# A change to a kernel

A Trainium2 kernel in raw Bass. Each change is traced through the code before it is run; then its result is given, and at the end why.

## The inputs

From the reference program:

~~~python
kernel_name = 'mk_dlrm_tower_d1_rec_r8_c8d6f2'
~~~

The reference program's inputs, by name, type and shape:

~~~text
r_gnn_feature: float32 [1024, 128]
ids: int32 [1024, 33]
tbl_0: float32 [1250, 128]
tbl_1: float32 [1000, 128]
tbl_2: float32 [125000, 128]
tbl_3: float32 [1250, 128]
tbl_4: float32 [1000, 128]
tbl_5: float32 [1250, 128]
tbl_6: float32 [1000, 128]
tbl_7: float32 [1000, 128]
tbl_8: float32 [12500, 128]
tbl_9: float32 [1000, 128]
tbl_10: float32 [1250, 128]
tbl_11: float32 [1000, 128]
tbl_12: float32 [1250, 128]
tbl_13: float32 [1250, 128]
tbl_14: float32 [1250, 128]
tbl_15: float32 [1000, 128]
tbl_16: float32 [1250, 128]
tbl_17: float32 [1250, 128]
tbl_18: float32 [12500, 128]
tbl_19: float32 [1000, 128]
tbl_20: float32 [1250, 128]
tbl_21: float32 [1000, 128]
tbl_22: float32 [1000, 128]
tbl_23: float32 [12500, 128]
tbl_24: float32 [1250, 128]
tbl_25: float32 [1250, 128]
tbl_26: float32 [12500, 128]
tbl_27: float32 [12500, 128]
tbl_28: float32 [1000, 128]
tbl_29: float32 [1000, 128]
tbl_30: float32 [1000, 128]
tbl_31: float32 [12500, 128]
tbl_32: float32 [12500, 128]
W_top1: float32 [384, 512]
b_top1: float32 [512]
W_top2: float32 [512, 256]
b_top2: float32 [256]
W_top3: float32 [256, 1]
L0_rec_attn_W: float32 [128, 128]
L0_rec_attn_b: float32 [128]
~~~

## The kernel

This version passes the check below. Parts that the changes do not touch are left out, as marked.

~~~python
import concourse.bass as bass
from concourse import mybir
from contextlib import ExitStack
BATCH, FIELDS, DIM, GNN = 1024, 33, 128, 128
VOCAB = [1250, 1000, 125000, 1250, 1000, 1250, 1000, 1000, 12500, 1000, 1250, 1000, 1250, 1250, 1250, 1000, 1250,
         1250, 12500, 1000, 1250, 1000, 1000, 12500, 1250, 1250, 12500, 12500, 1000, 1000, 1000, 12500, 12500]
HIDDEN1, HIDDEN2 = 512, 256
def dlrm_tower_kernel(nc, gnn_t, ids, tables, w_top1, b_top1, w_top2, b_top2, w_top3, attn_w_t, attn_b, out):
    fp32, fp32r, int32, uint32 = mybir.dt.float32, mybir.dt.float32r, mybir.dt.int32, mybir.dt.uint32
    ALU, ACT, AX = mybir.AluOpType, mybir.ActivationFunctionType, mybir.AxisListType
    P = 128
    TILES = BATCH // P
    SHIFTS = (FIELDS - 1) // 2
    PAIRS = SHIFTS * FIELDS
    HALF = PAIRS // 2
    WRAPPED = FIELDS + SHIFTS
    GROUPS, QUADS = 4, P // 4
    ITERS = QUADS // 2
    ROWS = 2 * GROUPS
    UNITS = ROWS // 2
    FINAL = 16
    FSTEPS = P // FINAL
    CHUNK = FINAL // 2
    EVEN = FIELDS + 1
    PARTS = 3 * FIELDS
    TGROUPS = (FIELDS + 3) // 4
    SPLIT = UNITS - 1
    LOW_PART_STEPS = 3
    LOW_FIELDS = FIELDS // LOW_PART_STEPS
    STEP_SLOTS = 8
    U_WEIGHTS, U_FINAL, U_NEXT = 2, 3, 3 + FSTEPS
    GATHERS = FIELDS // U_NEXT
    assert GATHERS * U_NEXT == FIELDS and U_NEXT + 2 + LOW_PART_STEPS == ITERS and U_FINAL == 3
    low_scratch = nc.dram_tensor("low_scratch", (BATCH, FIELDS, DIM), fp32).ap()
    raw_scratch = nc.dram_tensor("raw_scratch", (BATCH, FIELDS, DIM), fp32).ap()
    with ExitStack() as ctx:
        def sb(name, shape, dt=fp32):
            return ctx.enter_context(nc.sbuf_tensor(name, shape, dt))
        def sem(name):
            return ctx.enter_context(nc.semaphore(name))
# ... lines 41 to 44 left out
        inner = sb("inner", [P, UNITS, 2, PAIRS])
        inner_high = sb("inner_high", [P, SPLIT, 2, PAIRS], fp32r)
        inner_low = sb("inner_low", [P, SPLIT, 2, PAIRS], fp32r)
        fm = sb("fm", [P, 2, GROUPS, PAIRS])
        gnn = sb("gnn", [P, BATCH])
        gnn_col = sb("gnn_col", [P, 2, GROUPS, QUADS])
# ... lines 51 to 53 left out
        weights_t = sb("weights_t", [P, EVEN, P], fp32r)
        field_parts = sb("field_parts", [P, 2, CHUNK, DIM], fp32r)
        weighted = sb("weighted", [P, FINAL, FIELDS])
        attn_out = sb("attn_out", [P, BATCH])
        ident = sb("ident", [P, P])
        attn_w = sb("attn_w", [P, GNN])
# ... lines 60 to 62 left out
        w1 = sb("w1", [P, 3, HIDDEN1])
        w2 = sb("w2", [P, HIDDEN1 // P, HIDDEN2])
        w3 = sb("w3", [P, HIDDEN2 // P])
        b1 = sb("b1", [P, HIDDEN1 // P])
        b2 = sb("b2", [P, HIDDEN2 // P])
        neg_max = sb("neg_max", [P, 2])
        total = sb("total", [P, 2])
        result = sb("result", [1, BATCH])
        h1 = fields[:, :, :, :].rearrange("p a b f -> p (a b f)")[:, 0:4 * BATCH].rearrange("p (m b) -> p m b", m=4)
        h2 = rows[:, :, :].rearrange("p f d -> p (f d)")[:, 0:2 * BATCH].rearrange("p (m b) -> p m b", m=2)
        main_psum = ctx.enter_context(nc.psum_tensor("main_psum", [P, 2, 2, 512], fp32))
        scores_psum = ctx.enter_context(nc.psum_tensor("scores_psum", [P, 2, 512], fp32))
        side_psum = ctx.enter_context(nc.psum_tensor("side_psum", [P, 2, 512], fp32))
# ... lines 76 to 81 left out
        LOW_STORES = (2 * 16, 16)
        parts_loaded = [sem(f"parts_loaded{c}") for c in range(2)]
# ... lines 84 to 88 left out
        full_ready = sem("full_ready")
        staged = sem("staged")
        high_made = sem("high_made")
        split_ready = sem("split_ready")
        attn_w_split = sem("attn_w_split")
        main_done = sem("main_done")
        relu_done = sem("relu_done")
        gnn_col_cleared = sem("gnn_col_cleared")
        gnn_col_ready = sem("gnn_col_ready")
        scored = sem("scored")
# ... lines 99 to 104 left out
        weights_copied = sem("weights_copied")
        final_filled = sem("final_filled")
        final_multiplied = sem("final_multiplied")
        final_summed = sem("final_summed")
        ONE = 1
# ... lines 110 to 115 left out
        layer_filled = sem("layer_filled")
        layer_copied = sem("layer_copied")
        waits_passed = sem("waits_passed")
        SOFTMAX_STEPS = 4
        TOWER_COLUMNS = [slice(0, BATCH // 2), slice(BATCH // 2, BATCH - P), slice(BATCH - P, BATCH)]
        TOWER_BANKS = (HIDDEN1 + HIDDEN2) // P + 1
        step_banks = (side_psum, scores_psum)
        def last_slot(slot):
            if slot < 2:
                return field_parts[:, slot, :, :]
            buffer, at = ((inner_high, slot - 2) if slot < 5 else (inner_low, slot - 5))
            flat = buffer[:, :, :, :].rearrange("p u r q -> p (u r q)")
            return flat[:, CHUNK * DIM * at:CHUNK * DIM * (at + 1)].rearrange("p (b d) -> p b d", d=DIM)
        def wait(eng, semaphore, value):
            if not isinstance(value, int) or value > 0:
                eng.wait_ge(semaphore, value)
        def wait_apart(eng, *waits):
            for semaphore, value in waits:
                eng.wait_ge(semaphore, value)
                eng.sem_inc(waits_passed, 1)
        block = ctx.enter_context(nc.Block())
        @block.sync
        def _(sp):
# ... lines 139 to 158 left out
            def tile(T, has_prev, has_next):
                if has_next:
                    load_index(T + 1)
                if has_prev:
                    load_parts(T - 1)
                if has_next:
                    store_rows(T + 1)
# ... lines 166 to 179 left out
            T = TILES - 1
# ... lines 181 to 185 left out
            for chunk in range(2 * FSTEPS):
# ... lines 187 to 189 left out
                for part, source in enumerate((raw_scratch, low_scratch, raw_scratch)):
                    src = source[P * T + CHUNK * chunk:P * T + CHUNK * (chunk + 1), :, :]
                    dst = last_slot(slot)[part * FIELDS:(part + 1) * FIELDS, :, :].bitcast(fp32)
                    sp.dma_start(dst, src.rearrange("b j d -> j b d")).then_inc(last_parts_loaded[slot], 16)
            sp.wait_ge(layer_copied, TOWER_BANKS * len(TOWER_COLUMNS))
            sp.dma_start(out.rearrange("b o -> o b"), result[:, :]).then_inc(stored, 16)
            sp.wait_ge(stored, 16)
        @block.gpsimd
        def _(pool):
            def gather(T, f):
# ... lines 200 to 204 left out
                nc.gpsimd.indirect_dma_start(
                    out=rows[:, f, :], out_offset=None, in_=tables[f],
                    in_offset=bass.IndirectOffsetOnAxis(ap=index[:, f:f + 1], axis=0)).then_inc(gathered, 16)
            def set_column(T, u, s, first=False):
                t = 2 * u + s
                before = QUADS - 2 + s if first else t - 2
                if not first or s == 0 and not (isinstance(T, int) and T == 0):
                    wait_apart(pool, (scored, ITERS * T + (0 if first else u)))
                nc.gpsimd.tensor_copy(gnn_col[:, s, :, bass.ds(before, 1)].rearrange("p g o -> p (g o)"),
                                      zeros[:, :]).then_inc(gnn_col_cleared, 1)
                nc.gpsimd.tensor_copy(gnn_col[:, s, :, bass.ds(t, 1)].rearrange("p g o -> p (g o)"),
                                      gnn[:, bass.ts(T, P)].rearrange("p (g t) -> p g t", g=GROUPS)
                                      [:, :, bass.ds(t, 1)].rearrange("p g o -> p (g o)")).then_inc(gnn_col_ready, 1)
            def tile(T, has_next):
                for u in range(U_NEXT):
                    for s in range(2):
                        set_column(T, u, s, u == 0)
                    if has_next:
                        for f in range(GATHERS * u, GATHERS * (u + 1)):
                            gather(T + 1, f)
                with pool.Fori(U_NEXT, ITERS) as u:
                    for s in range(2):
                        set_column(T, u, s)
            for f in range(FIELDS):
# ... lines 229 to 241 left out
        def _(dve):
            def wrap_fields(T):
                dve.wait_ge(fields_copied, TGROUPS * (T + 1))
                f = fields[:, bass.ds(T % 2, 1), :, :].rearrange("p o b f -> p (o b) f")
                nc.vector.tensor_copy(f[:, :, FIELDS:WRAPPED], f[:, :, 0:SHIFTS]).then_inc(fields_wrapped, 1)
                dve.wait_ge(fields_wrapped, T + 1)
            def product(T, u, n):
                t = 2 * u + n // 2
                it = ITERS * T + u
                if not (isinstance(it, int) and it == 0):
                    if n == 0:
                        dve.wait_ge(main_done, ROWS * (it - 1) + 2)
                    else:
                        dve.wait_ge(split_ready, SPLIT * (it - 1) + n)
                start = (T % 2) * (P * WRAPPED) + (GROUPS // 2 * (n % 2) * QUADS + t) * WRAPPED
                row = 2 * P * WRAPPED
                left = bass.AP(fields, start, [[row, P], [QUADS * WRAPPED, 2], [0, SHIFTS], [1, FIELDS]])
                right = bass.AP(fields, start + 1, [[row, P], [QUADS * WRAPPED, 2], [1, SHIFTS], [1, FIELDS]])
                nc.vector.tensor_tensor(inner[:, n, :, :].rearrange("p r (k i) -> p r k i", k=SHIFTS), left, right,
                                        ALU.mult).then_inc(staged if n else full_ready, 1)
            def remainder(T, u, n):
                it = ITERS * T + u
                dve.wait_ge(high_made, SPLIT * it + n)
                nc.vector.tensor_tensor(inner_low[:, n - 1, :, :], inner[:, n, :, :],
                                        inner_high[:, n - 1, :, :].bitcast(fp32), ALU.subtract).then_inc(split_ready, 1)
            def iteration(T, u, after=None, between=()):
                steps = dict(enumerate(between))
                product(T, u, 0)
                for n in range(1, UNITS):
                    if steps.get(n - 1):
                        steps[n - 1]()
                    remainder(T, u, n)
                    if after:
                        product(*after, n)
            def make_low(T, third):
                n = LOW_PART_STEPS * T + third
                part = rows[:, LOW_FIELDS * third:LOW_FIELDS * (third + 1), :]
                to = low[:, third % 2, :, :]
                wait(dve, low_stored[third % 2], LOW_STORES[third % 2] * T + (16 if third == 2 else 0))
                nc.vector.tensor_scalar(to.bitcast(uint32), part.bitcast(uint32), 0xFFFFF000, None,
                                        ALU.bitwise_and).then_inc(low_masked, 1)
                dve.wait_ge(low_masked, n + 1)
                nc.vector.tensor_tensor(to, part, to, ALU.subtract).then_inc(low_made, 1)
            square = weights[:, 0:FIELDS * WRAPPED].rearrange("p (i j) -> p i j", j=WRAPPED)
            def softmax_max(T):
                dve.wait_ge(scored, ITERS * (T + 1))
                nc.vector.tensor_reduce(neg_max[:, 0:1], scores_psum[:, :, 0:HALF], AX.XY, ALU.max).then_inc(max_ready, 1)
                dve.wait_ge(max_ready, T + 1)
                nc.vector.tensor_scalar(neg_max[:, 1:2], neg_max[:, 0:1], -1.0, None, ALU.mult).then_inc(neg_max_ready, 1)
            def softmax_norm(T):
                dve.wait_ge(exp_done, T + 1)
# ... lines 293 to 308 left out
            def final(T, k, banks=side_psum):
                step = FSTEPS * T + k
                dve.wait_ge(final_filled, step + 1 + ONE)
                dve.wait_ge(final_summed, step + ONE)
                f = fields[:, bass.ds(T % 2, 1), bass.ds(FINAL * k, FINAL), 0:FIELDS].rearrange(
                    "p o (c b) f -> p (o c) b f", c=2)
                nc.vector.tensor_tensor(
                    weighted[:, :, :].rearrange("p (c b) f -> p c b f", c=2),
                    banks[:, :, 0:CHUNK * EVEN].rearrange("p c (b f) -> p c b f", f=EVEN)[:, :, :, 0:FIELDS],
                    f, ALU.mult).then_inc(final_multiplied, 1)
                dve.wait_ge(final_multiplied, step + 1 + ONE)
                nc.vector.tensor_reduce(attn_out[:, bass.ds(P * T + FINAL * k, FINAL)], weighted[:, :, :], AX.X,
                                        ALU.add).then_inc(final_summed, 1)
            def tile(T, has_prev, has_next):
# ... lines 323 to 328 left out
                    iteration(T, 1, (T, 2))
                    iteration(T, 2, (T, 3))
                iteration(T, U_FINAL, (T, U_FINAL + 1))
                with dve.Fori(U_FINAL + 1, U_NEXT + 1) as u:
                    iteration(T, u, (T, u + 1),
                              (None, None, lambda: final(T - 1, u - (U_FINAL + 1))) if has_prev else ())
                if has_prev:
                    wait_apart(dve, (weights_filled, TGROUPS * T))
                if has_next:
                    wait_apart(dve, (gathered, 16 * FIELDS * (T + 2)))
                for third in range(LOW_PART_STEPS):
                    u = U_NEXT + 1 + third
                    iteration(T, u, (T, u + 1), (lambda: make_low(T + 1, third),) if has_next else ())
                if has_next:
                    iteration(T, ITERS - 1, (T + 1, 0), (lambda: wrap_fields(T + 1),))
                else:
                    iteration(T, ITERS - 1)
            dve.sem_inc(final_multiplied, ONE)
            dve.sem_inc(final_summed, ONE)
            nc.vector.memset(weights[:, :], 0.0)
            nc.vector.memset(weights_t[:, :, :].bitcast(fp32), 0.0).then_inc(buffers_cleared, 1)
            dve.wait_ge(consts_loaded, 48)
            nc.vector.tensor_copy(attn_w_high[:, :], attn_w[:, :]).then_inc(attn_w_split, 1)
# ... lines 352 to 357 left out
            for third in range(LOW_PART_STEPS):
                make_low(0, third)
            wrap_fields(0)
            for n in range(1, UNITS):
                product(0, 0, n)
            tile(0, False, True)
            with dve.Fori(1, TILES - 1) as T:
# ... lines 365 to 373 left out
        def _(act):
            def relu(T, u, b):
                n = P * T + ROWS * u + b
                s, g = b // GROUPS, b % GROUPS
                act.wait_ge(main_done, n + 1)
                if b == 0:
                    wait(act, scored, ITERS * T + u)
                nc.scalar.activation(fm[:, s, g, :].rearrange("p (c h) -> p c h", c=2), main_psum[:, b % 2, :, 0:HALF],
                                     ACT.Relu, bias=attn_bias[:, 0:1]).then_inc(relu_done, 1)
            def exponentials(T):
                act.wait_ge(neg_max_ready, T + 1)
                at = weights[:, :].rearrange("p (i w) -> p w i", w=WRAPPED + 1)[:, 1:1 + SHIFTS, :]
                nc.scalar.activation(at.rearrange("p (c k) i -> p c k i", c=2),
                                     scores_psum[:, :, 0:HALF].rearrange("p c (k i) -> p c k i", i=FIELDS),
                                     ACT.Exp, bias=neg_max[:, 1:2], accum_out=total[:, 0:1]).then_inc(exp_done, 1)
# ... lines 389 to 394 left out
            def copy_fields(T, m):
# ... lines 396 to 398 left out
                nc.scalar.activation(f, side_psum[:, m % 2, 0:n * P].rearrange("p (f b) -> p f b", b=P),
                                     ACT.Copy).then_inc(fields_copied, 1)
            def high(T, u, n):
                it = ITERS * T + u
                act.wait_ge(staged, SPLIT * it + n)
                if not (isinstance(it, int) and it == 0):
                    act.wait_ge(main_done, ROWS * (it - 1) + 2 * (n + 1))
                nc.scalar.activation(inner_high[:, n - 1, :, :], inner[:, n, :, :], ACT.Copy).then_inc(high_made, 1)
            def iteration(T, u, after=None, also=None):
                for b in range(ROWS):
                    relu(T, u, b)
                    if after and b % 2 == 1 and b // 2 >= 1:
                        high(*after, b // 2)
                    if also:
                        also(b)
                if also:
                    also(ROWS)
            def tile(T, has_prev, has_next):
                def after_scores(b):
                    if b == GROUPS:
                        exponentials(T - 1)
                iteration(T, 0, (T, 1), after_scores if has_prev else None)
                iteration(T, 1, (T, 2))
                iteration(T, U_WEIGHTS, (T, U_WEIGHTS + 1), (lambda m: copy_weights(T - 1, m)) if has_prev else None)
                with act.Fori(U_FINAL, U_NEXT) as u:
                    iteration(T, u, (T, u + 1))
                if has_prev:
                    act.wait_ge(final_multiplied, FSTEPS * T + ONE)
                iteration(T, U_NEXT, (T, U_NEXT + 1), (lambda m: copy_fields(T + 1, m)) if has_next else None)
                with act.Fori(U_NEXT + 1, ITERS - 1) as u:
                    iteration(T, u, (T, u + 1))
                iteration(T, ITERS - 1, (T + 1, 0) if has_next else None)
            def tower(part, bank):
                cols = TOWER_COLUMNS[part]
                width = cols.stop - cols.start
                jobs = [(h1[:, m, cols], b1[:, m:m + 1]) for m in range(HIDDEN1 // P)]
                jobs += [(h2[:, m, cols], b2[:, m:m + 1]) for m in range(HIDDEN2 // P)]
                for to, bias in jobs:
                    act.wait_ge(layer_filled, bank + 1)
                    nc.scalar.activation(to, main_psum[:, bank % 2, 0, 0:width], ACT.Relu,
                                         bias=bias).then_inc(layer_copied, 1)
                    bank += 1
                act.wait_ge(layer_filled, bank + 1)
                nc.scalar.activation(result[0:1, cols], main_psum[0:1, bank % 2, 0, 0:width],
                                     ACT.Copy).then_inc(layer_copied, 1)
                return bank + 1
            for m in range(TGROUPS):
                copy_fields(0, m)
            act.wait_ge(consts_loaded, 48)
            act.wait_ge(buffers_cleared, 1)
            for n in range(1, UNITS):
                high(0, 0, n)
            tile(0, False, True)
            with act.Fori(1, TILES - 1) as T:
                tile(T, True, True)
            tile(TILES - 1, True, False)
            exponentials(TILES - 1)
            act.wait_ge(tower_loaded, 80)
            bank = tower(0, 0)
            for m in range(TGROUPS):
                copy_weights(TILES - 1, m)
            bank = tower(1, bank)
            tower(2, bank)
        @block.tensor
        def _(pe):
            def main(T, u, b):
                n = P * T + ROWS * u + b
                unit, row = b // 2, b % 2
                if row == 0:
                    it = ITERS * T + u
                    if unit == 0:
                        pe.wait_ge(full_ready, it + 1)
                    else:
                        pe.wait_ge(split_ready, SPLIT * it + unit)
                wait(pe, relu_done, n - 1)
                for c in range(2):
                    half = slice(c * HALF, (c + 1) * HALF)
                    if unit == 0:
                        passes = [(attn_w, inner[:, 0, row, half])]
                    else:
                        high, low_ = inner_high[:, unit - 1, row, half], inner_low[:, unit - 1, row, half]
                        passes = [(attn_w_high, high), (attn_w_low, high), (attn_w_high, low_)]
                    for i, (w, x) in enumerate(passes):
                        last = nc.tensor.matmul(main_psum[:, b % 2, c, 0:HALF], w[:, :], x, start=i == 0,
                                                stop=i == len(passes) - 1)
                last.then_inc(main_done, 1)
            def score(T, u, start=False, stop=False):
                it = ITERS * T + u
                pe.wait_ge(relu_done, ROWS * (it + 1))
                pe.wait_ge(gnn_col_ready, 2 * (it + 1))
                if start:
                    wait(pe, exp_done, T)
                for s in range(2):
                    for c in range(2):
                        for g in range(GROUPS):
                            last = nc.tensor.matmul(
                                scores_psum[QUADS * g:QUADS * (g + 1), c, 0:HALF], gnn_col[:, s, g, :],
                                fm[:, s, g, c * HALF:(c + 1) * HALF], start=start and s == 0, stop=stop and s == 1)
                last.then_inc(scored, 1)
            def transpose_weights(T, m):
                if m == 0:
                    pe.wait_ge(parts_ready, T + 1)
                    pe.wait_ge(fields_copied, TGROUPS * (TILES if isinstance(T, int) else T + 2))
                elif m >= 2:
                    pe.wait_ge(weights_copied, TGROUPS * T + m - 1)
                for i in range(4 * m, min(4 * m + 4, FIELDS)):
                    last = nc.tensor.transpose(side_psum[0:PARTS, m % 2, (i - 4 * m) * P:(i - 4 * m + 1) * P],
                                               weight_parts[:, i, :].bitcast(fp32), ident[:, :])
                last.then_inc(weights_filled, 1)
            def transpose_fields(T, m):
                if m == 0:
                    pe.wait_ge(gathered, 16 * FIELDS * (T + 1))
                    if not (isinstance(T, int) and T <= 1):
                        pe.wait_ge(final_multiplied, FSTEPS * (T - 1) + ONE)
                    else:
                        wait(pe, fields_copied, TGROUPS * T)
                elif m >= 2:
                    pe.wait_ge(fields_copied, TGROUPS * T + m - 1)
                for f in range(4 * m, min(4 * m + 4, FIELDS)):
                    last = nc.tensor.transpose(side_psum[:, m % 2, (f - 4 * m) * P:(f - 4 * m + 1) * P],
                                               rows[:, f, :], ident[:, :])
                last.then_inc(fields_filled, 1)
            def final(T, k):
                step = FSTEPS * T + k
                pe.wait_ge(weights_copied, TGROUPS * (T + 1))
                pe.wait_ge(final_multiplied, step + ONE)
                for c in range(2):
                    pe.wait_ge(parts_loaded[c], 48 * (step + 1))
                    for b in range(CHUNK):
                        at = weights_t[0:PARTS, :, bass.ds(FINAL * k + CHUNK * c + b, 1)].rearrange("p i o -> p (i o)")
                        last = nc.tensor.matmul(side_psum[:, c, EVEN * b:EVEN * (b + 1)],
                                                field_parts[0:PARTS, c, b, :], at, start=True, stop=True)
                last.then_inc(final_filled, 1)
            def last_final(k):
                step = FSTEPS * (TILES - 1) + k
                pe.wait_ge(final_multiplied, step - 1 + ONE)
                for c in range(2):
                    chunk = 2 * k + c
                    pe.wait_ge(last_parts_loaded[chunk % STEP_SLOTS], 48 * (chunk // STEP_SLOTS + 1))
                    for b in range(CHUNK):
                        last = nc.tensor.matmul(step_banks[k % 2][:, c, EVEN * b:EVEN * (b + 1)],
                                                last_slot(chunk % STEP_SLOTS)[0:PARTS, b, :],
                                                weights_t[0:PARTS, :, CHUNK * chunk + b], start=True, stop=True)
                last.then_inc(final_filled, 1)
            def iteration(T, u, also=None, step=None):
                for b in range(ROWS):
                    main(T, u, b)
                    if b == 0:
                        score(T, u - 1, start=isinstance(u, int) and u == 1)
                    if also:
                        also(b)
                    if b == GROUPS and step is not None:
                        final(T - 1, step)
                if also:
                    also(ROWS)
            def tile(T, has_prev, has_next):
                for b in range(ROWS):
                    main(T, 0, b)
                    if b == 0 and has_prev:
                        score(T - 1, ITERS - 1, stop=True)
                iteration(T, 1)
                iteration(T, U_WEIGHTS, (lambda m: transpose_weights(T - 1, m)) if has_prev else None)
                with pe.Fori(U_FINAL, U_NEXT) as u:
                    iteration(T, u, step=u - U_FINAL if has_prev else None)
                iteration(T, U_NEXT, (lambda m: transpose_fields(T + 1, m)) if has_next else None)
                with pe.Fori(U_NEXT + 1, ITERS) as u:
                    iteration(T, u)
            pe.sem_inc(final_filled, ONE)
            pe.wait_ge(ident_made, 1)
            for m in range(TGROUPS):
# ... lines 569 to 572 left out
            with pe.Fori(1, TILES - 1) as T:
                tile(T, True, True)
            tile(TILES - 1, True, False)
            score(TILES - 1, ITERS - 1, stop=True)
            def tower(part, bank):
                cols = TOWER_COLUMNS[part]
                width = cols.stop - cols.start
                layers = [[(w1[:, 0, m * P:(m + 1) * P], gnn[:, cols]), (w1[:, 1, m * P:(m + 1) * P], attn_out[:, cols])]
                          for m in range(HIDDEN1 // P)]
                layers += [[(w2[:, k, m * P:(m + 1) * P], h1[:, k, cols]) for k in range(HIDDEN1 // P)]
                           for m in range(HIDDEN2 // P)]
                layers += [[(w3[:, k:k + 1], h2[:, k, cols]) for k in range(HIDDEN2 // P)]]
                for job, terms in enumerate(layers):
                    if job in (HIDDEN1 // P, HIDDEN1 // P + HIDDEN2 // P):
                        pe.wait_ge(layer_copied, bank)
                    else:
                        wait(pe, layer_copied, bank - 1)
                    outputs = 1 if job == len(layers) - 1 else P
                    for i, (w, x) in enumerate(terms):
                        last = nc.tensor.matmul(main_psum[0:outputs, bank % 2, 0, 0:width], w, x, start=i == 0,
                                                stop=i == len(terms) - 1)
                    last.then_inc(layer_filled, 1)
                    bank += 1
                return bank
            pe.wait_ge(tower_loaded, 80)
            pe.wait_ge(w1_summed, 1)
            pe.wait_ge(relu_done, BATCH)
            pe.wait_ge(final_summed, FSTEPS * (TILES - 1) + ONE)
            bank = tower(0, 0)
            for m in range(TGROUPS):
                transpose_weights(TILES - 1, m)
            pe.wait_ge(weights_copied, TGROUPS * TILES)
            for k in range(FSTEPS // 2):
                last_final(k)
            bank = tower(1, bank)
            for k in range(FSTEPS // 2, FSTEPS):
                last_final(k)
            pe.wait_ge(final_summed, FSTEPS * TILES + ONE)
            tower(2, bank)
def kernel(**inputs):
    import numpy as np
    import concourse.bacc as bacc
# ... lines 615 to 617 left out
    def dram(name, array):
        array = np.ascontiguousarray(array)
        arrays[name] = array
        return nc.dram_tensor(name, array.shape, mybir.dt.from_np(array.dtype), kind="ExternalInput").ap()
    def columns(vector):
        return np.asarray(vector).reshape(-1, 128).T
    out = nc.dram_tensor("out", (BATCH, 1), mybir.dt.float32, kind="ExternalOutput").ap()
# ... lines 625 to 640 left out
~~~

## The check

Each version is built for the chip and then run in the instruction-level simulator with its race detector on. The run must end, and the outputs must be finite and agree with the reference within bounds. A version can fail by a data race, a semaphore race, a deadlock, NaN or inf, wrong values, a read of memory that it has not written, or a refusal by the build. The simulator fills memory that was never written with NaN and refuses most reads of bytes that still belong to an earlier tile.

## Change 1, to the kernel above

~~~diff
--- before.py
+++ after.py
@@ -28,9 +28,15 @@
     LOW_PART_STEPS = 3
     LOW_FIELDS = FIELDS // LOW_PART_STEPS
     STEP_SLOTS = 8
-    U_WEIGHTS, U_FINAL, U_NEXT = 2, 3, 3 + FSTEPS
-    GATHERS = FIELDS // U_NEXT
-    assert GATHERS * U_NEXT == FIELDS and U_NEXT + 2 + LOW_PART_STEPS == ITERS and U_FINAL == 3
+    U_WEIGHTS, U_FINAL, U_NEXT = 2, 3, 12
+    U_LOOKUPS = 11
+    GATHERS = FIELDS // U_LOOKUPS
+    SPLIT = UNITS // 2
+    FULL = UNITS - SPLIT
+    LOW_PART_STEPS = 3
+    LOW_FIELDS = FIELDS // LOW_PART_STEPS
+    STEP_SLOTS = 6
+    assert GATHERS * U_LOOKUPS == FIELDS and U_NEXT + 1 + LOW_PART_STEPS == ITERS and U_FINAL + FSTEPS < U_NEXT
     low_scratch = nc.dram_tensor("low_scratch", (BATCH, FIELDS, DIM), fp32).ap()
     raw_scratch = nc.dram_tensor("raw_scratch", (BATCH, FIELDS, DIM), fp32).ap()
     with ExitStack() as ctx:
@@ -118,12 +124,15 @@
         waits_passed = sem("waits_passed")
         SOFTMAX_STEPS = 4
         TOWER_COLUMNS = [slice(0, BATCH // 2), slice(BATCH // 2, BATCH - P), slice(BATCH - P, BATCH)]
-        TOWER_BANKS = (HIDDEN1 + HIDDEN2) // P + 1
+        TOWER_JOBS = [(cols, layer, m) for cols in TOWER_COLUMNS
+                      for layer, outputs in enumerate((HIDDEN1 // P, HIDDEN2 // P, 1)) for m in range(outputs)]
+        TOWER_LAST = len(TOWER_JOBS) * 2 // 3
+        TOWER_EARLY = HIDDEN1 // P
         step_banks = (side_psum, scores_psum)
         def last_slot(slot):
             if slot < 2:
                 return field_parts[:, slot, :, :]
-            buffer, at = ((inner_high, slot - 2) if slot < 5 else (inner_low, slot - 5))
+            buffer, at = ((inner_high, slot - 2) if slot < 4 else (inner_low, slot - 4))
             flat = buffer[:, :, :, :].rearrange("p u r q -> p (u r q)")
             return flat[:, CHUNK * DIM * at:CHUNK * DIM * (at + 1)].rearrange("p (b d) -> p b d", d=DIM)
         def wait(eng, semaphore, value):
@@ -191,7 +200,7 @@
                     src = source[P * T + CHUNK * chunk:P * T + CHUNK * (chunk + 1), :, :]
                     dst = last_slot(slot)[part * FIELDS:(part + 1) * FIELDS, :, :].bitcast(fp32)
                     sp.dma_start(dst, src.rearrange("b j d -> j b d")).then_inc(last_parts_loaded[slot], 16)
-            sp.wait_ge(layer_copied, TOWER_BANKS * len(TOWER_COLUMNS))
+            sp.wait_ge(layer_copied, len(TOWER_JOBS))
             sp.dma_start(out.rearrange("b o -> o b"), result[:, :]).then_inc(stored, 16)
             sp.wait_ge(stored, 16)
         @block.gpsimd
@@ -208,21 +217,21 @@
             def set_column(T, u, s, first=False):
                 t = 2 * u + s
                 before = QUADS - 2 + s if first else t - 2
-                if not first or s == 0 and not (isinstance(T, int) and T == 0):
-                    wait_apart(pool, (scored, ITERS * T + (0 if first else u)))
+                if not first or not (isinstance(T, int) and T == 0):
+                    wait_apart(pool, (scored, 2 * (ITERS * T + u) + s - 1))
                 nc.gpsimd.tensor_copy(gnn_col[:, s, :, bass.ds(before, 1)].rearrange("p g o -> p (g o)"),
                                       zeros[:, :]).then_inc(gnn_col_cleared, 1)
                 nc.gpsimd.tensor_copy(gnn_col[:, s, :, bass.ds(t, 1)].rearrange("p g o -> p (g o)"),
                                       gnn[:, bass.ts(T, P)].rearrange("p (g t) -> p g t", g=GROUPS)
                                       [:, :, bass.ds(t, 1)].rearrange("p g o -> p (g o)")).then_inc(gnn_col_ready, 1)
             def tile(T, has_next):
-                for u in range(U_NEXT):
+                for u in range(U_LOOKUPS):
                     for s in range(2):
                         set_column(T, u, s, u == 0)
                     if has_next:
                         for f in range(GATHERS * u, GATHERS * (u + 1)):
                             gather(T + 1, f)
-                with pool.Fori(U_NEXT, ITERS) as u:
+                with pool.Fori(U_LOOKUPS, ITERS) as u:
                     for s in range(2):
                         set_column(T, u, s)
             for f in range(FIELDS):
@@ -249,30 +258,32 @@
                 t = 2 * u + n // 2
                 it = ITERS * T + u
                 if not (isinstance(it, int) and it == 0):
-                    if n == 0:
-                        dve.wait_ge(main_done, ROWS * (it - 1) + 2)
+                    if n % 2 == 0:
+                        dve.wait_ge(main_done, ROWS * (it - 1) + 2 * (n + 1))
                     else:
-                        dve.wait_ge(split_ready, SPLIT * (it - 1) + n)
+                        dve.wait_ge(split_ready, SPLIT * (it - 1) + n // 2 + 1)
                 start = (T % 2) * (P * WRAPPED) + (GROUPS // 2 * (n % 2) * QUADS + t) * WRAPPED
                 row = 2 * P * WRAPPED
                 left = bass.AP(fields, start, [[row, P], [QUADS * WRAPPED, 2], [0, SHIFTS], [1, FIELDS]])
                 right = bass.AP(fields, start + 1, [[row, P], [QUADS * WRAPPED, 2], [1, SHIFTS], [1, FIELDS]])
                 nc.vector.tensor_tensor(inner[:, n, :, :].rearrange("p r (k i) -> p r k i", k=SHIFTS), left, right,
-                                        ALU.mult).then_inc(staged if n else full_ready, 1)
+                                        ALU.mult).then_inc(staged if n % 2 else full_ready, 1)
             def remainder(T, u, n):
                 it = ITERS * T + u
-                dve.wait_ge(high_made, SPLIT * it + n)
-                nc.vector.tensor_tensor(inner_low[:, n - 1, :, :], inner[:, n, :, :],
-                                        inner_high[:, n - 1, :, :].bitcast(fp32), ALU.subtract).then_inc(split_ready, 1)
+                dve.wait_ge(high_made, SPLIT * it + n // 2 + 1)
+                nc.vector.tensor_tensor(inner_low[:, n // 2, :, :], inner[:, n, :, :],
+                                        inner_high[:, n // 2, :, :].bitcast(fp32), ALU.subtract).then_inc(split_ready, 1)
             def iteration(T, u, after=None, between=()):
                 steps = dict(enumerate(between))
-                product(T, u, 0)
-                for n in range(1, UNITS):
-                    if steps.get(n - 1):
-                        steps[n - 1]()
-                    remainder(T, u, n)
-                    if after:
-                        product(*after, n)
+                for n in range(UNITS):
+                    if n % 2 == 0:
+                        product(T, u, n)
+                    else:
+                        remainder(T, u, n)
+                        if after:
+                            product(*after, n)
+                    if steps.get(n):
+                        steps[n]()
             def make_low(T, third):
                 n = LOW_PART_STEPS * T + third
                 part = rows[:, LOW_FIELDS * third:LOW_FIELDS * (third + 1), :]
@@ -284,7 +295,7 @@
                 nc.vector.tensor_tensor(to, part, to, ALU.subtract).then_inc(low_made, 1)
             square = weights[:, 0:FIELDS * WRAPPED].rearrange("p (i j) -> p i j", j=WRAPPED)
             def softmax_max(T):
-                dve.wait_ge(scored, ITERS * (T + 1))
+                dve.wait_ge(scored, QUADS * (T + 1))
                 nc.vector.tensor_reduce(neg_max[:, 0:1], scores_psum[:, :, 0:HALF], AX.XY, ALU.max).then_inc(max_ready, 1)
                 dve.wait_ge(max_ready, T + 1)
                 nc.vector.tensor_scalar(neg_max[:, 1:2], neg_max[:, 0:1], -1.0, None, ALU.mult).then_inc(neg_max_ready, 1)
@@ -329,20 +340,22 @@
                     iteration(T, 1, (T, 2))
                     iteration(T, 2, (T, 3))
                 iteration(T, U_FINAL, (T, U_FINAL + 1))
-                with dve.Fori(U_FINAL + 1, U_NEXT + 1) as u:
-                    iteration(T, u, (T, u + 1),
-                              (None, None, lambda: final(T - 1, u - (U_FINAL + 1))) if has_prev else ())
+                iteration(T, U_FINAL + 1, (T, U_FINAL + 2))
+                with dve.Fori(U_FINAL + 2, U_NEXT + 1) as u:
+                    iteration(T, u, (T, u + 1), (lambda: final(T - 1, u - (U_FINAL + 2)),) if has_prev else ())
                 if has_prev:
                     wait_apart(dve, (weights_filled, TGROUPS * T))
                 if has_next:
                     wait_apart(dve, (gathered, 16 * FIELDS * (T + 2)))
                 for third in range(LOW_PART_STEPS):
                     u = U_NEXT + 1 + third
-                    iteration(T, u, (T, u + 1), (lambda: make_low(T + 1, third),) if has_next else ())
-                if has_next:
-                    iteration(T, ITERS - 1, (T + 1, 0), (lambda: wrap_fields(T + 1),))
-                else:
-                    iteration(T, ITERS - 1)
+                    low_step = lambda: make_low(T + 1, third)
+                    if u < ITERS - 1:
+                        iteration(T, u, (T, u + 1), (low_step,) if has_next else ())
+                    elif has_next:
+                        iteration(T, u, (T + 1, 0), (lambda: wrap_fields(T + 1), None, low_step))
+                    else:
+                        iteration(T, u)
             dve.sem_inc(final_multiplied, ONE)
             dve.sem_inc(final_summed, ONE)
             nc.vector.memset(weights[:, :], 0.0)
@@ -358,7 +371,7 @@
             for third in range(LOW_PART_STEPS):
                 make_low(0, third)
             wrap_fields(0)
-            for n in range(1, UNITS):
+            for n in (1, 3):
                 product(0, 0, n)
             tile(0, False, True)
             with dve.Fori(1, TILES - 1) as T:
@@ -376,8 +389,8 @@
                 n = P * T + ROWS * u + b
                 s, g = b // GROUPS, b % GROUPS
                 act.wait_ge(main_done, n + 1)
-                if b == 0:
-                    wait(act, scored, ITERS * T + u)
+                if g == 0:
+                    wait(act, scored, 2 * (ITERS * T + u) + s - 1)
                 nc.scalar.activation(fm[:, s, g, :].rearrange("p (c h) -> p c h", c=2), main_psum[:, b % 2, :, 0:HALF],
                                      ACT.Relu, bias=attn_bias[:, 0:1]).then_inc(relu_done, 1)
             def exponentials(T):
@@ -400,14 +413,14 @@
                                      ACT.Copy).then_inc(fields_copied, 1)
             def high(T, u, n):
                 it = ITERS * T + u
-                act.wait_ge(staged, SPLIT * it + n)
+                act.wait_ge(staged, SPLIT * it + n // 2 + 1)
                 if not (isinstance(it, int) and it == 0):
                     act.wait_ge(main_done, ROWS * (it - 1) + 2 * (n + 1))
-                nc.scalar.activation(inner_high[:, n - 1, :, :], inner[:, n, :, :], ACT.Copy).then_inc(high_made, 1)
+                nc.scalar.activation(inner_high[:, n // 2, :, :], inner[:, n, :, :], ACT.Copy).then_inc(high_made, 1)
             def iteration(T, u, after=None, also=None):
                 for b in range(ROWS):
                     relu(T, u, b)
-                    if after and b % 2 == 1 and b // 2 >= 1:
+                    if after and b % 4 == 3:
                         high(*after, b // 2)
                     if also:
                         also(b)
@@ -428,25 +441,22 @@
                 with act.Fori(U_NEXT + 1, ITERS - 1) as u:
                     iteration(T, u, (T, u + 1))
                 iteration(T, ITERS - 1, (T + 1, 0) if has_next else None)
-            def tower(part, bank):
-                cols = TOWER_COLUMNS[part]
+            def tower(job):
+                cols, layer, m = TOWER_JOBS[job]
                 width = cols.stop - cols.start
-                jobs = [(h1[:, m, cols], b1[:, m:m + 1]) for m in range(HIDDEN1 // P)]
-                jobs += [(h2[:, m, cols], b2[:, m:m + 1]) for m in range(HIDDEN2 // P)]
-                for to, bias in jobs:
-                    act.wait_ge(layer_filled, bank + 1)
-                    nc.scalar.activation(to, main_psum[:, bank % 2, 0, 0:width], ACT.Relu,
-                                         bias=bias).then_inc(layer_copied, 1)
-                    bank += 1
-                act.wait_ge(layer_filled, bank + 1)
-                nc.scalar.activation(result[0:1, cols], main_psum[0:1, bank % 2, 0, 0:width],
-                                     ACT.Copy).then_inc(layer_copied, 1)
-                return bank + 1
+                act.wait_ge(layer_filled, job + 1)
+                if layer == 2:
+                    nc.scalar.activation(result[0:1, cols], main_psum[0:1, job % 2, 0, 0:width],
+                                         ACT.Copy).then_inc(layer_copied, 1)
+                else:
+                    to, bias = ((h1, b1), (h2, b2))[layer]
+                    nc.scalar.activation(to[:, m, cols], main_psum[:, job % 2, 0, 0:width], ACT.Relu,
+                                         bias=bias[:, m:m + 1]).then_inc(layer_copied, 1)
             for m in range(TGROUPS):
                 copy_fields(0, m)
             act.wait_ge(consts_loaded, 48)
             act.wait_ge(buffers_cleared, 1)
-            for n in range(1, UNITS):
+            for n in (1, 3):
                 high(0, 0, n)
             tile(0, False, True)
             with act.Fori(1, TILES - 1) as T:
@@ -454,11 +464,12 @@
             tile(TILES - 1, True, False)
             exponentials(TILES - 1)
             act.wait_ge(tower_loaded, 80)
-            bank = tower(0, 0)
+            for job in range(TOWER_EARLY):
+                tower(job)
             for m in range(TGROUPS):
                 copy_weights(TILES - 1, m)
-            bank = tower(1, bank)
-            tower(2, bank)
+            for job in range(TOWER_EARLY, len(TOWER_JOBS)):
+                tower(job)
         @block.tensor
         def _(pe):
             def main(T, u, b):
@@ -466,34 +477,32 @@
                 unit, row = b // 2, b % 2
                 if row == 0:
                     it = ITERS * T + u
-                    if unit == 0:
-                        pe.wait_ge(full_ready, it + 1)
+                    if unit % 2 == 0:
+                        pe.wait_ge(full_ready, FULL * it + unit // 2 + 1)
                     else:
-                        pe.wait_ge(split_ready, SPLIT * it + unit)
+                        pe.wait_ge(split_ready, SPLIT * it + unit // 2 + 1)
                 wait(pe, relu_done, n - 1)
                 for c in range(2):
                     half = slice(c * HALF, (c + 1) * HALF)
-                    if unit == 0:
-                        passes = [(attn_w, inner[:, 0, row, half])]
+                    if unit % 2 == 0:
+                        passes = [(attn_w, inner[:, unit, row, half])]
                     else:
-                        high, low_ = inner_high[:, unit - 1, row, half], inner_low[:, unit - 1, row, half]
+                        high, low_ = inner_high[:, unit // 2, row, half], inner_low[:, unit // 2, row, half]
                         passes = [(attn_w_high, high), (attn_w_low, high), (attn_w_high, low_)]
                     for i, (w, x) in enumerate(passes):
                         last = nc.tensor.matmul(main_psum[:, b % 2, c, 0:HALF], w[:, :], x, start=i == 0,
                                                 stop=i == len(passes) - 1)
                 last.then_inc(main_done, 1)
-            def score(T, u, start=False, stop=False):
-                it = ITERS * T + u
-                pe.wait_ge(relu_done, ROWS * (it + 1))
-                pe.wait_ge(gnn_col_ready, 2 * (it + 1))
+            def score(T, u, s, start=False, stop=False):
+                q = 2 * (ITERS * T + u) + s
+                pe.wait_ge(relu_done, GROUPS * (q + 1))
+                pe.wait_ge(gnn_col_ready, q + 1)
                 if start:
                     wait(pe, exp_done, T)
-                for s in range(2):
-                    for c in range(2):
-                        for g in range(GROUPS):
-                            last = nc.tensor.matmul(
-                                scores_psum[QUADS * g:QUADS * (g + 1), c, 0:HALF], gnn_col[:, s, g, :],
-                                fm[:, s, g, c * HALF:(c + 1) * HALF], start=start and s == 0, stop=stop and s == 1)
+                for c in range(2):
+                    for g in range(GROUPS):
+                        last = nc.tensor.matmul(scores_psum[QUADS * g:QUADS * (g + 1), c, 0:HALF], gnn_col[:, s, g, :],
+                                                fm[:, s, g, c * HALF:(c + 1) * HALF], start=start, stop=stop)
                 last.then_inc(scored, 1)
             def transpose_weights(T, m):
                 if m == 0:
@@ -518,17 +527,18 @@
                     last = nc.tensor.transpose(side_psum[:, m % 2, (f - 4 * m) * P:(f - 4 * m + 1) * P],
                                                rows[:, f, :], ident[:, :])
                 last.then_inc(fields_filled, 1)
-            def final(T, k):
+            def final(T, k, c):
                 step = FSTEPS * T + k
-                pe.wait_ge(weights_copied, TGROUPS * (T + 1))
-                pe.wait_ge(final_multiplied, step + ONE)
-                for c in range(2):
-                    pe.wait_ge(parts_loaded[c], 48 * (step + 1))
-                    for b in range(CHUNK):
-                        at = weights_t[0:PARTS, :, bass.ds(FINAL * k + CHUNK * c + b, 1)].rearrange("p i o -> p (i o)")
-                        last = nc.tensor.matmul(side_psum[:, c, EVEN * b:EVEN * (b + 1)],
-                                                field_parts[0:PARTS, c, b, :], at, start=True, stop=True)
-                last.then_inc(final_filled, 1)
+                if c == 0:
+                    pe.wait_ge(weights_copied, TGROUPS * (T + 1))
+                    pe.wait_ge(final_multiplied, step + ONE)
+                pe.wait_ge(parts_loaded[c], 48 * (step + 1))
+                for b in range(CHUNK):
+                    at = weights_t[0:PARTS, :, bass.ds(FINAL * k + CHUNK * c + b, 1)].rearrange("p i o -> p (i o)")
+                    last = nc.tensor.matmul(side_psum[:, c, EVEN * b:EVEN * (b + 1)],
+                                            field_parts[0:PARTS, c, b, :], at, start=True, stop=True)
+                if c == 1:
+                    last.then_inc(final_filled, 1)
             def last_final(k):
                 step = FSTEPS * (TILES - 1) + k
                 pe.wait_ge(final_multiplied, step - 1 + ONE)
@@ -540,29 +550,30 @@
                                                 last_slot(chunk % STEP_SLOTS)[0:PARTS, b, :],
                                                 weights_t[0:PARTS, :, CHUNK * chunk + b], start=True, stop=True)
                 last.then_inc(final_filled, 1)
-            def iteration(T, u, also=None, step=None):
+            def iteration(T, u, before=None, also=None, step=None):
                 for b in range(ROWS):
                     main(T, u, b)
-                    if b == 0:
-                        score(T, u - 1, start=isinstance(u, int) and u == 1)
+                    if b == 1 and before:
+                        score(*before, 1, stop=isinstance(u, int) and u == 0)
+                    if b == GROUPS + 1:
+                        score(T, u, 0, start=isinstance(u, int) and u == 0)
                     if also:
                         also(b)
-                    if b == GROUPS and step is not None:
-                        final(T - 1, step)
+                    if b % GROUPS == GROUPS - 1 and step is not None:
+                        final(T - 1, step, b // GROUPS)
                 if also:
                     also(ROWS)
             def tile(T, has_prev, has_next):
-                for b in range(ROWS):
-                    main(T, 0, b)
-                    if b == 0 and has_prev:
-                        score(T - 1, ITERS - 1, stop=True)
-                iteration(T, 1)
-                iteration(T, U_WEIGHTS, (lambda m: transpose_weights(T - 1, m)) if has_prev else None)
-                with pe.Fori(U_FINAL, U_NEXT) as u:
-                    iteration(T, u, step=u - U_FINAL if has_prev else None)
-                iteration(T, U_NEXT, (lambda m: transpose_fields(T + 1, m)) if has_next else None)
+                iteration(T, 0, (T - 1, ITERS - 1) if has_prev else None)
+                iteration(T, 1, (T, 0))
+                iteration(T, U_WEIGHTS, (T, U_WEIGHTS - 1), (lambda m: transpose_weights(T - 1, m)) if has_prev else None)
+                with pe.Fori(U_FINAL, U_FINAL + FSTEPS) as u:
+                    iteration(T, u, (T, u - 1), step=u - U_FINAL if has_prev else None)
+                for u in range(U_FINAL + FSTEPS, U_NEXT):
+                    iteration(T, u, (T, u - 1))
+                iteration(T, U_NEXT, (T, U_NEXT - 1), (lambda m: transpose_fields(T + 1, m)) if has_next else None)
                 with pe.Fori(U_NEXT + 1, ITERS) as u:
-                    iteration(T, u)
+                    iteration(T, u, (T, u - 1))
             pe.sem_inc(final_filled, ONE)
             pe.wait_ge(ident_made, 1)
             for m in range(TGROUPS):
@@ -573,42 +584,44 @@
             with pe.Fori(1, TILES - 1) as T:
                 tile(T, True, True)
             tile(TILES - 1, True, False)
-            score(TILES - 1, ITERS - 1, stop=True)
-            def tower(part, bank):
-                cols = TOWER_COLUMNS[part]
-                width = cols.stop - cols.start
-                layers = [[(w1[:, 0, m * P:(m + 1) * P], gnn[:, cols]), (w1[:, 1, m * P:(m + 1) * P], attn_out[:, cols])]
-                          for m in range(HIDDEN1 // P)]
-                layers += [[(w2[:, k, m * P:(m + 1) * P], h1[:, k, cols]) for k in range(HIDDEN1 // P)]
-                           for m in range(HIDDEN2 // P)]
-                layers += [[(w3[:, k:k + 1], h2[:, k, cols]) for k in range(HIDDEN2 // P)]]
-                for job, terms in enumerate(layers):
-                    if job in (HIDDEN1 // P, HIDDEN1 // P + HIDDEN2 // P):
-                        pe.wait_ge(layer_copied, bank)
-                    else:
-                        wait(pe, layer_copied, bank - 1)
-                    outputs = 1 if job == len(layers) - 1 else P
-                    for i, (w, x) in enumerate(terms):
-                        last = nc.tensor.matmul(main_psum[0:outputs, bank % 2, 0, 0:width], w, x, start=i == 0,
-                                                stop=i == len(terms) - 1)
-                    last.then_inc(layer_filled, 1)
-                    bank += 1
-                return bank
+            score(TILES - 1, ITERS - 1, 1, stop=True)
+            def tower(job):
+                cols, layer, m = TOWER_JOBS[job]
+                if layer == 0:
+                    terms = [(w1[:, 0, m * P:(m + 1) * P], gnn[:, cols]), (w1[:, 1, m * P:(m + 1) * P], attn_out[:, cols])]
+                elif layer == 1:
+                    terms = [(w2[:, k, m * P:(m + 1) * P], h1[:, k, cols]) for k in range(HIDDEN1 // P)]
+                else:
+                    terms = [(w3[:, k:k + 1], h2[:, k, cols]) for k in range(HIDDEN2 // P)]
+                if layer > 0 and m == 0:
+                    pe.wait_ge(layer_copied, job)
+                else:
+                    wait(pe, layer_copied, job - 1)
+                outputs = 1 if layer == 2 else P
+                for i, (w, x) in enumerate(terms):
+                    last = nc.tensor.matmul(main_psum[0:outputs, job % 2, 0, 0:cols.stop - cols.start], w, x,
+                                            start=i == 0, stop=i == len(terms) - 1)
+                last.then_inc(layer_filled, 1)
             pe.wait_ge(tower_loaded, 80)
             pe.wait_ge(w1_summed, 1)
             pe.wait_ge(relu_done, BATCH)
             pe.wait_ge(final_summed, FSTEPS * (TILES - 1) + ONE)
-            bank = tower(0, 0)
+            for job in range(TOWER_EARLY):
+                tower(job)
             for m in range(TGROUPS):
                 transpose_weights(TILES - 1, m)
             pe.wait_ge(weights_copied, TGROUPS * TILES)
-            for k in range(FSTEPS // 2):
+            job = TOWER_EARLY
+            for k in range(FSTEPS):
                 last_final(k)
-            bank = tower(1, bank)
-            for k in range(FSTEPS // 2, FSTEPS):
-                last_final(k)
+                if job < TOWER_LAST:
+                    tower(job)
+                    job += 1
+            for job in range(job, TOWER_LAST):
+                tower(job)
             pe.wait_ge(final_summed, FSTEPS * TILES + ONE)
-            tower(2, bank)
+            for job in range(TOWER_LAST, len(TOWER_JOBS)):
+                tower(job)
 def kernel(**inputs):
     import numpy as np
     import concourse.bacc as bacc
~~~

### Trace

1. Hunks in diff order.
 - Constants: `U_NEXT` 11→12, `U_LOOKUPS = 11`, `SPLIT = UNITS // 2` rebound and `FULL` bound before the buffers, `STEP_SLOTS = 6`.
 - Tower: `TOWER_JOBS`, `TOWER_LAST`, `TOWER_EARLY`; `last_slot` split over `inner_high`/`inner_low`; SP's wait on `layer_copied`.
 - Pool: `set_column` counts `scored` per half; loop bounds.
 - DVE: `product`, `remainder`, `iteration`, `softmax_max`, `tile`, prologue (`inner`, `inner_low`, `full_ready`, `staged`, `split_ready`).
 - ACT: `relu`, `high`, `iteration`, `tower`, prologue.
 - PE: `main`, `score` per `s`, `final` per `c`, `iteration`, `tile`, tower (`main_psum`, `scores_psum`, `side_psum`).

2. Constants. UNITS=4, SPLIT=2, FULL=2, FSTEPS=8, ITERS=16. The assert reads 3*11=33, 12+1+3=16 and 11<12, all true. `inner_high` and `inner_low` shrink to 2*2*528=2112 words per partition. Slots 2,3 take words 0..2047 of high and slots 4,5 the same of low. 2048 ≤ 2112, so no slice leaves its buffer, and SBUF use falls.

3. Split units 1 and 3. DVE per iteration `it`: product(it,0), remainder(it,1), product(it+1,1), product(it,2), remainder(it,3), product(it+1,3). `staged` reaches 2it+1 and 2it+2 for units 1 and 3; `high` waits `SPLIT * it + n // 2 + 1`, the same numbers. Does `high` overwrite `inner_high` under PE? It waits `main_done` ≥ 8(it-1)+4 or +8, covering main b=2,3 or b=6,7 of it-1. `remainder` waits `high_made`, so its write to `inner_low` inherits that order. product(it+1,1) waits `split_ready` 2it+1: ACT has read `inner[:, 1]` and the remainder has finished. Prologue (1,3) runs with `it` 0, first use. Ordered at it=0, a middle it and 127.

4. Full units 0 and 2. PE waits `full_ready` 2it+1 and 2it+2; DVE makes them in that order. The overwrite waits `main_done` 8(it-1)+2 and +6, covering b=0,1 and b=4,5. At it=0 there is no reader. Every reader of an even unit is PE, so one semaphore suffices.

5. Scores. Count q=2it+s. `set_column` waits `scored` ≥ q-1, so score q-2, the last user of `gnn_col[:, s]`, is complete. First trips: T=0,u=0 skips; u=1,s=0 waits 1; u=1,s=1 waits 2. In tile 1, u=0,s=0 waits 31. `relu` uses the same number at b=0 and b=4 for `fm[:, s]`; -1 and 0 are skipped by `wait`. PE waits `relu_done` 4(q+1) and `gnn_col_ready` q+1.

6. Can ACT and PE block each other here? relu(it,0) needs q=2it-2, issued by PE at b=5 of it-1. relu(it,4) needs q=2it-1, issued at b=1 of it, before main(it,2). That score needs relus only up to the end of it-1. At b=5 the score needs relu(it,3), which needs main(it,3). No cycle; the total is 256 with the final `score(TILES - 1, ITERS - 1, 1, stop=True)`.

7. Start of accumulation. `start` is now only on q=32T, whose matmuls cover four quadrants in each of two banks, one group apiece. It waits `exp_done` T at b=5. exponentials(T-1) follows relu(T,0,4), which needs main(T,0,4), already issued, and product(T,0,2). `softmax_max` waits 32T scores, the last issued at b=1, before main(T,0,2) needs a remainder. The DVE lines that place the softmax steps are left out. Step indices 0, 1, 2 still fall after product 0, after the unit-1 work and before remainder 3, so a step 2 waiting for the exponentials finds product(T,0,2) issued. The Trainium skill's PSUM page says `first_mm` clears bank × quadrant bits; no other group is open in these regions.

8. Finals. PE runs step k at u=3+k, c=0 after b=3 and c=1 after b=7; DVE consumes it at u=5+k. For k, PE waits `final_multiplied` for k-1, which DVE does in iteration u+1. Is that a cycle? DVE needs iteration u completed: high(u,3) comes from ACT iteration u-1. Then product(u+1,0) needs `main_done` 8u+2, and PE has issued b=0..3 before waiting. Then `final_filled` for k-1 came at b=7 of u-1. Example k=1, u=4: DVE goes to iteration 5, main_done 34 relative to the tile, given. It advances. c=1 follows c=0 on PE, so both banks of `side_psum` are free of DVE, and DVE waits for the increment after c=1.

9. Step 7: PE at u=10, DVE at u=12 after product(T,12,0). ACT before iteration 12 and PE's `transpose_fields` after main(T,12,0) wait for it. DVE needs only main(T,11,1) and highs from ACT iterations up to 10, so it passes. `copy_fields` then overwrites the older fields half after its last reader.

10. Low parts and wrap. u=13,14,15 for thirds 0,1,2; each lambda is called in its own trip, so `third` is right. At u=15 wrap_fields(T+1) runs at n=0, before product(T+1,0,1). `make_low` third 2 runs at n=2 and keeps its `low_stored` wait. The last gathers are issued at Pool u=10, ahead of the waits for `gathered` of PE (at u=12) and DVE (after u=12). The waits inside `gather` and `store_rows` are left out.

11. Tower. 21 jobs, last third from 14, early 4. PE: jobs 0–3, transposes, last_final(0), job 4, … last_final(7), job 11, then 12, 13, then the `final_summed` wait, then 14–20. ACT: 0–3, copies, 4–20, the same order. Bank job%2 waits for job-2 copied; layer changes at jobs 4, 6, 11, 13, 18, 20 wait for all earlier copies. Jobs 7–10 read `attn_out` columns 512..895, tiles 4..6, covered by the wait for 57. `h1` ends at word 4096 of fields half 0 (6272 words); tile 7 uses half 1, so the DVE finals are not touched.

12. Last slots: chunks 0,1 use slots 0,1; 6,7 return to them with target 96; 12–15 use slots 0–3 with target 144. Three steps separate reuse, and `last_final` uses the same modulus. SP's slot assignment and reuse waits are left out in part, so they cannot be checked. Bank reuse is guarded by `final_multiplied` step-1+ONE, meaning step-2 is finished.

13. Forecast: nothing printed fails. The riskiest new access is PE's early `final` at b=3 against DVE's later consumer; `pe.wait_ge(final_multiplied, step + ONE)` orders it, and product(u+1,0)'s `main_done` wait is already satisfiable. The remaining doubt lies in the hidden softmax placement and SP slot waits. The version should pass.

Verdict before the run: it passes the check (chance of passing: 86 in 100).

### Result

The version passed the check.

## Why change 1 passed

A near version failed with a data race:

~~~text
RaceCondition: Single-core race (core 0)
READ(inner) without proper synchronization with prior op WRITE(inner) which is DVE instruction #21, but this READ is only synchronized with DVE instructions through #18.
Prior Instruction I-1288 : DVE TensorTensor wait:S[main_done]>=2 out=[dt.float32@inner_set:[[4224, 128], [1, 1056]]] in=[dt.float32@fields_set+98:[[12544, 128], [1568, 2], [0, 16], [1, 33]], dt.float32@fields_set+99:[[12544, 128], [1568, 2], [1, 16], [1, 33]]] op=AluOpType.mult  update:S[full_ready]++1
[cut]
~~~

From that version to this one:

~~~diff
--- before.py
+++ after.py
@@ -486,5 +486,5 @@
                     half = slice(c * HALF, (c + 1) * HALF)
                     if unit % 2 == 0:
-                        passes = [(attn_w, inner[:, 0, row, half])]
+                        passes = [(attn_w, inner[:, unit, row, half])]
                     else:
                         high, low_ = inner_high[:, unit // 2, row, half], inner_low[:, unit // 2, row, half]
~~~

Even units are read raw from `inner`, so the unit that PE reads must be the one its semaphores cover. DVE writes `inner[:, n]` and raises `full_ready` for units 0 and 2. PE waits `FULL * it + unit // 2 + 1`, which is 1 and 2 in the first iteration, and reads `inner[:, unit, row, half]`. The next overwrite waits `ROWS * (it - 1) + 2 * (n + 1)`: 2 for unit 0 and 6 for unit 2, after b=0,1 and after b=4,5.

The near version read `inner[:, 0, row, half]` for every even unit. The message's write has `wait:S[main_done]>=2`, raises `full_ready`, and its `inner_set` access starts at no offset. That is `product(0, 1, 0)`, the third `full_ready` increment, released after b=1. The printed part of the message does not name the reader, but says that it is synchronized only through DVE instruction #18. Three instructions before `product(0, 1, 0)`, #21, DVE issues `product(0, 0, 2)`, the second `full_ready` increment. So the reader is `main(0, 0, 4)` or `main(0, 0, 5)`, which waited only for `full_ready` 2, and nothing ordered that read with the write. With `unit`, those reads take unit 2, whose overwrite waits for 6. The rule comes from the message: a read must be synchronized with the prior write. The counts come from the code. The near version would also have used unit 0's products for unit 2, which is likely wrong values (not run to that point).

On a chip. No chip run of this version is shown, and a pass in the simulator leaves that open.

The trace in hindsight. The forecast was right. Step 4 decided it: `full_ready` 2it+1 and 2it+2, and overwrites waiting `main_done` 8(it-1)+2 and +6. It took for granted that PE reads the unit it waits for, without quoting `inner[:, unit, row, half]`, the one operand the near version had wrong. Step 13 named another place, the early `final`, as the riskiest. 

Steps 7, 10 and 12 left the softmax placement, the waits in `gather` and `store_rows`, and SP's slot waits open, since those lines are left out. The result settles these for this simulator run only.

To carry over. When units of a buffer are reassigned between a direct path and a split path, check for each unit that the operand's index is the one covered by both the ready wait of its reader and the overwrite wait of its writer.
